# A change to a kernel

A Trainium2 kernel in raw Bass. Each change is traced through the code before it is run; then its result is given, and at the end why.

## The inputs

From the reference program:

~~~python
kernel_name = 'mk_vit_tower_postln_d4_tok_img768_r4_2fa9ba'
~~~

The reference program's inputs, by name, type and shape:

~~~text
x: float32 [64, 3, 96, 96]
L0_tok_W_proj: float32 [192, 768]
L0_tok_b_proj: float32 [192]
L0_attn_W_up: float32 [192, 576]
L0_attn_conv_w: float32 [288, 1, 4]
L0_attn_conv_b: float32 [288]
L0_attn_Wq: float32 [288, 288]
L0_attn_Wk: float32 [288, 288]
L0_attn_Wv: float32 [288, 288]
L0_attn_Wi: float32 [864, 8]
L0_attn_bi: float32 [8]
L0_attn_Wf: float32 [864, 8]
L0_attn_bf: float32 [8]
L0_attn_norm_w: float32 [288]
L0_attn_skip: float32 []
L0_attn_W_down: float32 [288, 192]
L0_ffn_w_in: float32 [1024, 192]
L0_ffn_g_in: float32 [192]
L0_ffn_w_out: float32 [192, 512]
L0_ffn_g_out: float32 [512]
L1_attn_w_qkv: float32 [576, 192]
L1_attn_b_qkv: float32 [576]
L1_attn_w_proj: float32 [192, 192]
L1_attn_b_proj: float32 [192]
L1_attn_projection: float32 [64, 16]
L1_ffn_ln1_g: float32 [192]
L1_ffn_ln1_b: float32 [192]
L1_ffn_qkv_w: float32 [192, 576]
L1_ffn_qkv_b: float32 [576]
L1_ffn_proj_w: float32 [192, 192]
L1_ffn_proj_b: float32 [192]
L1_ffn_ln2_g: float32 [192]
L1_ffn_ln2_b: float32 [192]
L1_ffn_gate_w: float32 [192, 8]
L1_ffn_w1: float32 [8, 192, 768]
L1_ffn_b1: float32 [8, 768]
L1_ffn_w2: float32 [8, 768, 192]
L1_ffn_b2: float32 [8, 192]
L2_attn_W_mem: float32 [192, 204]
L2_attn_conv_k: float32 [4, 1, 204]
L2_attn_W_q: float32 [192, 768]
L2_attn_theta_d_raw: float32 [1, 1, 12, 16, 4]
L2_attn_decay_slopes: float32 [12]
L2_attn_score_scale: float32 [12]
L2_attn_tanh_scale: float32 [12]
L2_attn_W_re: float32 [12, 16, 96]
L2_attn_W_im: float32 [12, 16, 96]
L2_attn_norm_scale: float32 [1, 1, 12, 16]
L2_attn_gate_W: float32 [192, 12]
L2_attn_gate_b: float32 [12]
L2_attn_skip_down_W: float32 [192, 48]
L2_attn_skip_up_W: float32 [48, 1152]
L2_attn_highway_scale: float32 [1, 1, 12, 1]
L2_attn_out_W: float32 [576, 192]
L2_ffn_gate_w: float32 [16, 192]
L2_ffn_shared_wg: float32 [2, 192, 768]
L2_ffn_shared_wu: float32 [2, 192, 768]
L2_ffn_shared_wd: float32 [2, 768, 192]
L2_ffn_wg: float32 [16, 192, 768]
L2_ffn_wu: float32 [16, 192, 768]
L2_ffn_wd: float32 [16, 768, 192]
L3_attn_w_in: float32 [576, 192]
L3_attn_w_out: float32 [192, 192]
L3_ffn_router_w: float32 [192, 8]
L3_ffn_wi: float32 [8, 192, 768]
L3_ffn_wo: float32 [8, 768, 192]
~~~

## The kernel

This version passes the check below. Parts that the changes do not touch are left out, as marked.

~~~python
from contextlib import ExitStack
import concourse.bass as bass
from concourse import mybir
F32 = mybir.dt.float32
BF16 = mybir.dt.bfloat16
ALU = mybir.AluOpType
ACT = mybir.ActivationFunctionType
AX = mybir.AxisListType.X
AXY = mybir.AxisListType.XY
D = 192
CH = 96
IMG = 36
T = 3 * IMG
NT = 22
G = 2
NP = NT // G
C = G * T
BIG = 1e30
LN_EPS = 1e-5
EXP_LN = "natural_log_exp_and_others"
BLOCK = 128
MAXB = 51
TOK = 64 * IMG
DEPTH = (TOK + BLOCK - 1) // BLOCK
WAY = 4
FF = 512
LAST = D + 2
# ... lines 28 to 37 left out
    def then(self, ins, sem=None):
        if sem is None:
            self.n += 1
            ins.then_inc(self.chain, 1)
            self.eng.wait_ge(self.chain, self.n)
        else:
            ins.then_inc(sem, 1)
            self.eng.wait_ge(sem, self.now)
# ... lines 46 to 49 left out
class Stage:
    def __init__(self, nc, name, cst):
        self.nc, self.name, self.ctx = nc, name, ExitStack()
        self.psum, self.bank, self.cst = cst.get("psum"), 0, cst
        self.own, self.before = [], cst.get("semaphores", [])
# ... lines 55 to 60 left out
    def sb(self, name, shape, dt=F32):
        return self.ctx.enter_context(self.nc.sbuf_tensor(f"{self.name}_{name}", shape, dt))
# ... lines 63 to 89 left out
class Ahead:
    def __init__(self, nc, A, cst, plans):
        self.nc, self.ctx, self.cst = nc, ExitStack(), cst
        self.A, self.plans = A, plans
# ... lines 94 to 104 left out
    def sb(self, name, shape, dt=F32):
        return self.ctx.enter_context(self.nc.sbuf_tensor(f"ahead_{self.key}_{name}", shape, dt))
def bcast(ap, n):
    return bass.AP(tensor=ap.tensor, offset=ap.offset, ap=[[0, n]] + list(ap.ap))
# ... lines 109 to 140 left out
    def add(self, L, y, x=None):
# ... lines 142 to 174 left out
    for L in lanes:
        L.need(*need)
        L.settle()
        ins = make(L.u)
# ... lines 179 to 189 left out
    def add(self, L, y, x=None):
# ... lines 191 to 211 left out
def stage_tok(nc, A, h, cst):
    K = 768 // 128
    with Stage(nc, "tok", cst) as S:
# ... lines 215 to 217 left out
        py = S.ps([128, 4, 512])
        s_w, s_const, s_y, s_h = S.sems("w", "const", "y", "h")
        s_x = S.sems(*(f"x{p}" for p in range(NP)))
        with nc.Block() as block:
            @block.sync
            def _(sp):
                sp.dma_start(w[:], A["tok_w"].rearrange("(k p) n -> p k n", p=128)).then_inc(s_w, 16)
                for p in range(NP):
                    sp.dma_start(x[:, p].rearrange("p k n -> p (k n)"), A["x"][p]).then_inc(s_x[p], 16)
                    if p == 0:
                        sp.dma_start(b[:], bcast(A["tok_b"], T)).then_inc(s_w, 16)
# ... lines 229 to 233 left out
            def _(pe):
                pe.wait_ge(s_w, 32)
# ... lines 236 to 246 left out
            def _(dve):
                dve.wait_ge(s_w, 32)
                for t in range(NT):
                    dve.wait_ge(s_y, t + 1)
                    dve.tensor_tensor(h[:, t, :], py[0:T, t % 4, 0:D], b[:], ALU.add).then_inc(s_h, 1)
def clear_rows(sp, cst, half):
    shelves = cst["xs"].rearrange("(a p) n -> p a n", p=BLOCK)[:, half * 8 * DEPTH:(half + 1) * 8 * DEPTH + half]
# ... lines 254 to 263 stand in the diff
    wvT = S.sb("wvT", [CH, MC, INNER])
# ... lines 265 to 284 stand in the diff
        (wvT[:], A["ml_wvT"].rearrange("(k p) n -> p k n", p=CH)),
        (wgq[:], A["ml_wgq"].rearrange("(k p) n -> p k n", p=128)),
# ... lines 287 to 299 stand in the diff
def stage_mlstm(nc, A, h, cst):
    NH, DH, INNER, MC = 8, 36, 288, 3
# ... lines 302 to 319 stand in the diff
        gf = S.sb("gf", [NH, 6, C])
        gm = S.sb("gm", [128, C])
        thr = S.sb("thr", [T, G, NH])
        dd = S.sb("dd", [T, G, 2, 4 * T])
        cc = S.sb("cc", [T, G, 2, 4 * T])
# ... lines 325 to 343 stand in the diff
        with nc.Block() as block:
            @block.sync
            def _(sp):
                S.arrived(sp, s_w)
# ... lines 348 to 350 left out
            def _(pool):
                def products(p):
                    pool.wait_ge(c_xs, MC * (p + 1))
                    pool.wait_ge(c_sz, p + 1)
                    if p:
# ... lines 356 to 362 stand in the diff
                    pool.wait_ge(g_y, p + 1)
                    pool.wait_ge(g_m, 2 * p + 2)
                    for a in range(2):
                        r = slice(64 * a, 64 * a + NH)
                        ins = pool.tensor_tensor(right[r], gm[r, :].rearrange("p (u n) -> p u n", u=G).unsqueeze(2).broadcast_to([NH, G, 4, T]),
# ... lines 368 to 376 stand in the diff
                    spread_peaks(p)
                    if p in (5, 10):
                        pool.wait_ge(g_r, p + 1)
# ... lines 380 to 382 left out
            def _(pe):
                def turn(p):
                    if p:
                        pe.wait_ge(c_v, p)
# ... lines 387 to 428 stand in the diff
                    if p:
                        pe.wait_ge(c_e, 4 * p)
                    project(p, wq, 4, p_q, True)
                def keys(p):
                    if p:
                        pe.wait_ge(c_c, 4 * p)
                    project(p, wk, 6, p_k, False)
                def thresholds(p):
                    pe.wait_ge(g_t, p + 1)
                    for u in range(G):
                        ins = pe.transpose(bank(2)[0:T, u * NH:u * NH + NH], gf[:, 5, cols(u)], ident[0:NH, 0:NH])
                    ins.then_inc(p_t, 1)
                def scores(p):
# ... lines 442 to 446 left out
                    if p + 1 < NP:
                        pe.wait_ge(c_xm, 2 * p + 4)
                        pe.wait_ge(c_z, 2 * p + 4)
# ... lines 450 to 464 left out
                def attend(p):
                    pe.wait_ge(c_v, p + 1)
                    for u in range(G):
                        for a in range(2):
# ... lines 469 to 471 left out
                            for j in range(4):
                                hd = 2 * j + a
                                ins = pe.matmul(bank(2 + u)[0:T, hd * 37:hd * 37 + 37], cc[:, u, a, j * T:j * T + T], vs[:, p % 2, u, hd, :],
                                                start=(a == 0 and j == 0), stop=True, skip_group_check=True)
                    ins.then_inc(p_o, 1)
                def turn_back(p):
# ... lines 478 to 485 stand in the diff
                    if p + 1 < NP:
# ... lines 487 to 516 stand in the diff
                up(1)
                thresholds(0)
                for p in range(NP):
                    more = p + 1 < NP
                    scores(p)
                    if more:
                        values(p + 1)
# ... lines 524 to 535 left out
                        bits.totals(pe)
                    if more:
                        thresholds(p + 1)
            @block.scalar
# ... lines 540 to 552 stand in the diff
                    if p:
                        act.wait_ge(g_y, p)
                    for m in range(MC):
                        act.wait_ge(c_conv, MC * p + m + 1)
                        act.activation(xs[:, m], xc[:, m], ACT.Silu).then_inc(c_xs, 1)
                    act.wait_ge(c_z, 2 * p + 2)
                    act.activation(sz[:], zr[:], ACT.Silu).then_inc(c_sz, 1)
# ... lines 560 to 570 left out
                def roots(p):
# ... lines 572 to 574 left out
                    act.activation(sm[:, 4], sm[:, 4], ACT.Exp, scale=-0.5).then_inc(n_root, 1)
                def gates(p):
                    act.wait_ge(g_f, p + 1)
                    act.activation(gf[:, 1], gf[:, 1], ACT.Exp, scale=-1.0).then_inc(g_e, 1)
                    act.wait_ge(g_e, p + 1)
                    act.activation(gf[:, 1], gf[:, 1], ACT.Ln, bias=1.0).then_inc(g_l, 1)
                def queries(p):
                    act.wait_ge(g_i, p + 1)
                    for i in range(2):
                        act.wait_ge(p_q, 2 * p + i + 1)
                        act.copy(qT[:, 2 * i:2 * i + 2], pair(4 + i, 2, 128)).then_inc(c_q, 1)
# ... lines 586 to 619 left out
            def _(dve):
                L, N = Chain(dve, g_line), Chain(dve, n_line)
                def conv(p):
                    if p:
                        dve.wait_ge(c_xs, MC * p)
                    by_image = lambda x, m: x[:, m].rearrange("p (g n) -> p g n", n=IMG)
                    for j in range(4):
                        for m in range(MC):
                            if j == 0:
                                dve.wait_ge(c_xm, 2 * p + 1 + m // 2)
                                ins = dve.tensor_scalar(xc[:, m], xm[:, m], cw[:, m, 3:4], cb[:, m:m + 1], ALU.mult, ALU.add)
                            else:
                                ins = dve.scalar_tensor_tensor(by_image(xc, m)[:, :, j:], by_image(xm, m)[:, :, 0:IMG - j], cw[:, m, 3 - j:4 - j],
                                                               by_image(xc, m)[:, :, j:], ALU.mult, ALU.add)
                            if j == 3:
                                ins.then_inc(c_conv, 1)
                        if j < 3:
                            Y.then(ins)
                def values(p):
                    dve.wait_ge(p_v, p + 1)
                    if p >= 2:
                        dve.wait_ge(p_o, p - 1)
# ... lines 642 to 649 stand in the diff
                    if p:
                        dve.wait_ge(g_r, p)
                    L.then(dve.scalar_tensor_tensor(gf[:, 2], gf[:, 0], 0.0, gf[:, 1], ALU.min, ALU.subtract))
                    L.then(dve.tensor_tensor_scan(gf[:, 3], first0[:], gf[:, 2], 0.0, ALU.mult, ALU.add))
                    L.then(dve.tensor_tensor(gf[:, 4], gf[:, 4], gf[:, 3], ALU.subtract))
                    dve.tensor_tensor_scan(gm[0:NH], firstneg[:], gf[:, 4], 0.0, ALU.add, ALU.max).then_inc(g_m, 1)
                    dve.tensor_copy(left[32:32 + NH], gf[:, 4])
                    dve.tensor_copy(left[96:96 + NH], gf[:, 4])
                    dve.wait_ge(g_m, 2 * p + 1)
                    dve.tensor_copy(gm[64:64 + NH], gm[0:NH]).then_inc(g_m, 1)
                    dve.scalar_tensor_tensor(gf[:, 5], gf[:, 3], -1.0, gm[0:NH], ALU.mult, ALU.subtract).then_inc(g_t, 1)
                def keys(p):
                    for i in range(2):
                        dve.wait_ge(p_k, 2 * p + i + 1)
                        dve.tensor_copy(kT[:, 2 * i:2 * i + 2], pair(6 + i, 2, 128)).then_inc(c_k, 1)
# ... lines 665 to 685 left out
                def normalise(p):
# ... lines 687 to 692 left out
                    N.then(dve.tensor_tensor(r, r, sm[:, 1], ALU.mult))
                    dve.tensor_tensor(hn[:], heads(2)[:, :, :, 0:DH], r.unsqueeze(3).broadcast_to([T, G, NH, DH]), ALU.mult).then_inc(c_hn, 1)
                def gated(p):
                    dve.wait_ge(p_hn, p + 1)
# ... lines 697 to 703 stand in the diff
                def settle(g):
                    dve.wait_ge(rest.root, g + 1)
                    for t in range(*rest.groups[g]):
                        rest.level(dve, t)
# ... lines 708 to 715 left out
                dve.wait_ge(s_w, 1)
                per = wv[:].rearrange("p k (h n) -> p (k h) n", n=DH)
                W = Chain(dve, s_mean)
                W.then(dve.tensor_reduce(wmean[:], per, AX, ALU.add))
                W.then(dve.tensor_scalar(wmean[:], wmean[:], 1.0 / DH, None, ALU.mult))
                dve.tensor_tensor(per, per, wmean[:].unsqueeze(2).broadcast_to([CH, MC * NH, DH]), ALU.subtract).then_inc(s_wv, 1)
# ... lines 722 to 734 stand in the diff
                conv(1)
                for p in range(NP):
                    more = p + 1 < NP
                    weigh(p)
                    if more:
                        values(p + 1)
# ... lines 741 to 777 left out
class BitWeights:
    SPOT = 500
    def __init__(self, S, cst):
        self.bufs, self.bank, self.K = cst["ahead"]["bf"], S.psum[:, 7, :], None
# ... lines 782 to 796 left out
    def scalar(self, act, i):
        w1, w2, rnd, wsc = self.bufs[0], self.bufs[1], self.bufs[7], self.bufs[9]
        act.wait_ge(self.scaled, 1)
        if i < 2:
            act.activation(w1[:, i], w1[:, i], ACT.Identity, bias=rnd[0:CH, 0:1], scale=wsc[0:CH, 2:3]).then_inc(self.rounded, 1)
        else:
            act.activation(w2[:], w2[:], ACT.Identity, bias=rnd[:, 0:1], scale=wsc[:, 3:4]).then_inc(self.rounded, 1)
# ... lines 804 to 828 left out
def stage_bitffn(nc, A, h, cst):
    TOP = 127.0 / 1e-5
    ident, side, half = cst["ident"], cst["side"], cst["half"]
    with Stage(nc, "bf", cst) as S:
# ... lines 833 to 841 left out
        SUM, PEAK, RSTD, RW, STEP, INV, SCALE, DEQ = range(8)
        groups = ((0, 4), (4, 10), (10, NT))
        rest = Rest(S, h, ((0, 8), (8, 18), (18, NT)))
        bank = lambda b: S.psum[:, b, :]
# ... lines 846 to 856 left out
        with nc.Block() as block:
# ... lines 858 to 974 left out
            def _(act):
# ... lines 976 to 981 left out
                def quantised(p):
                    act.wait_ge(v_qi, group_of(G * p) + 1)
                    for u in range(G):
                        t = G * p + u
                        act.activation(side[:, t, :], side[:, t, :], ACT.Identity, bias=rnd[0:T, 0:1],
                                       scale=first(SCALE, t, t + 1)).then_inc(a_xs, 1)
# ... lines 988 to 993 left out
                def gated(t):
# ... lines 995 to 999 left out
                    act.activation(sg[:, u], bank(2 * u + 1)[0:T, :], ACT.Silu, scale=first(DEQ, t, t + 1)).then_inc(a_sg, 1)
# ... lines 1001 to 1005 left out
                def requantised(t):
                    p, u = t // G, t % G
                    act.wait_ge(v_qm, p + 1)
                    act.activation(pg[:, p % 3, u], pg[:, p % 3, u], ACT.Identity, bias=rnd[0:T, 0:1],
                                   scale=second(SCALE, t, t + 1)).then_inc(a_ys, 1)
# ... lines 1011 to 1124 left out
def weights_performer(S, A):
    wqk = S.sb("wqk", [CH + 1, 2, 2 * D])
    wv = S.sb("wv", [CH + 1, 2, D])
    wo = S.sb("wo", [CH + 1, 2, D])
    proj = S.sb("proj", [CH, 128])
    bufs = (wqk, wv, wo, proj)
# ... lines 1131 to 1136 left out
    def __init__(self, S, h, groups, mv=None):
# ... lines 1138 to 1173 left out
def stage_performer(nc, A, h, cst):
    NH, DH, GR, M = 12, 16, 3, 64
    ident, same = cst["ident"], cst["same"]
    with Stage(nc, "pf", cst) as S:
        (wqk, wv, wo, proj) = cst["ahead"]["pf"]
        hT = S.sb("hT", [CH + 1, 2, 2, C])
# ... lines 1180 to 1189 left out
        bank = lambda b: S.psum[:, b, :]
# ... lines 1191 to 1194 left out
        def cols(u):
            return slice(u * T, u * T + T)
        with nc.Block() as block:
# ... lines 1198 to 1204 left out
            def _(pool):
                F = Chain(pool, s_fix)
# ... lines 1207 to 1213 left out
            def _(pe):
# ... lines 1215 to 1238 left out
                def values(p):
                    pe.wait_ge(c_q, p + 1)
                    for u in range(G):
                        for k in range(2):
                            n = CH + k
                            ins = pe.matmul(bank(BY)[0:T, u * D:u * D + D], hT[0:n, p % 2, k, cols(u)], wv[0:n, k, :],
                                            start=(k == 0), stop=(k == 1))
                    ins.then_inc(p_v, 1)
                def features(p, x, done):
                    for m in range(2):
                        for j in range(GR):
                            r = slice(32 * j, 32 * j + 32)
                            ins = pe.matmul(bank(j)[:, m * C:m * C + C], proj[r, :], x[r, m, :], start=(m == 0), stop=True,
                                            skip_group_check=True)
# ... lines 1253 to 1331 left out
            def _(act):
# ... lines 1333 to 1347 left out
                def values(p):
                    act.wait_ge(p_v, p + 1)
                    if p >= 2:
                        act.wait_ge(p_o, 2 * (p - 1))
                    for u in range(G):
                        flat = vz[:, p % 2, u].rearrange("p a b n -> p (a b n)").rearrange("p (a n) -> p a n", n=64)
                        for e in range(2):
                            src = bank(BY)[0:T, u * D:u * D + D].rearrange("p (a e n) -> p a e n", e=2, n=DH)[:, :, e, :]
                            ins = act.copy(flat[:, :, 48 * e:48 * e + DH], src)
                    ins.then_inc(c_v, 1)
# ... lines 1358 to 1446 left out
        ins = dve.bn_stats(self.st[:, t, :], self.src[:, t, :])
# ... lines 1448 to 1466 left out
def weights_attention(S, A):
    wqk = S.sb("wqk", [CH + 1, 2, 2 * D])
    wv = S.sb("wv", [CH + 1, 2, D])
# ... lines 1470 to 1473 left out
    bufs = (wqk, wv, wo, lg, lb, kmask)
# ... lines 1475 to 1479 left out
def stage_attention(nc, A, h, cst):
    NH, DH, GR = 12, 16, 3
    ident, smask, side = cst["ident"], cst["smask"], cst["side"]
    with Stage(nc, "at", cst) as S:
        (wqk, wv, wo, lg, lb, kmask) = cst["ahead"]["at"]
        r2 = S.sb("r2", [T, 3, NT])
        xn = S.sb("xn", [T, 2, G, D])
        hT = S.sb("hT", [CH + 1, 2, 2, C])
# ... lines 1488 to 1498 left out
        after = Rest(S, side, [(0, 8), (8, 16), (16, 20), (20, 22)], cst["mv"])
        bank = lambda b: S.psum[:, b, :]
# ... lines 1501 to 1504 left out
        def cols(u):
            return slice(u * T, u * T + T)
        with nc.Block() as block:
# ... lines 1508 to 1512 left out
            def _(pool):
                F = Chain(pool, s_fix)
# ... lines 1515 to 1527 left out
            def _(pe):
# ... lines 1529 to 1558 left out
                def values(p):
                    pe.wait_ge(c_q, p + 1)
                    for u in range(G):
                        for k in range(2):
                            n = CH + k
                            ins = pe.matmul(bank(BY)[0:T, u * D:u * D + D], hT[0:n, p % 2, k, cols(u)], wv[0:n, k, :],
                                            start=(k == 0), stop=(k == 1))
                    ins.then_inc(p_v, 1)
# ... lines 1567 to 1654 left out
            def _(act):
# ... lines 1656 to 1661 left out
                def queries(p):
                    act.wait_ge(p_q, p + 1)
                    act.activation(q[:, p % 2], bank(BY)[0:CH, 0:2 * C].rearrange("p (m n) -> p m n", m=2), ACT.Copy,
                                   scale=DH ** -0.5).then_inc(c_q, 1)
                def values(p):
                    act.wait_ge(p_v, p + 1)
                    for u in range(G):
                        flat = vz[:, p % 2, u].rearrange("p a b n -> p (a b n)").rearrange("p (a n) -> p a n", n=64)
                        for e in range(2):
                            src = bank(BY)[0:T, u * D:u * D + D].rearrange("p (a e n) -> p a e n", e=2, n=DH)[:, :, e, :]
                            ins = act.copy(flat[:, :, 48 * e:48 * e + DH], src)
                        ins.then_inc(c_v, 1)
# ... lines 1674 to 1778 left out
def choose(dve, chose, iota, picks, a, b, TOP, E):
    for x, y in ((a, min(b, NT - 1)), (NT - 1, b)):
        if x < y:
            rows = own(x)
# ... lines 1783 to 1789 left out
def send_rows(pool, cst, rows, TOP, tiles):
    for t in tiles:
        n = own(t)
        for c in range(TOP):
            at = bass.IndirectOffsetOnAxis(ap=cst["spots"][0:n, t, c:c + 1], axis=0)
# ... lines 1795 to 1824 left out
def make_route(kind):
# ... lines 1826 to 1829 left out
    def stage_route(nc, A, h, cst):
        ident, side, mv, gates, xT, spots, owner, place, mine = [
            cst[k] for k in "ident side mv gates xT spots owner place mine".split()]
        rows = xT[0:T].rearrange("p a n -> p (a n)")[:, 0:NT * LAST].rearrange("p (t n) -> p t n", n=LAST) if gelu else cst["hw"]
# ... lines 1834 to 1836 left out
        with Stage(nc, "rt_" + kind, cst) as S:
# ... lines 1838 to 1840 left out
            hT = S.sb("hT", [128, 2, 2, C])
# ... lines 1842 to 1846 left out
            both = S.sb("both", [T, NT, E]) if TOP == 2 else chose[:, :, 0]
# ... lines 1848 to 1864 left out
            with nc.Block() as block:
# ... lines 1866 to 1877 left out
                def _(pe):
# ... lines 1879 to 1888 left out
                    def logits(p):
# ... lines 1890 to 1894 left out
                        for u in range(G):
                            o, cols = (2 * p + u - groups[g][0]) * E, slice(u * T, (u + 1) * T)
# ... lines 1897 to 2035 left out
        self.rows = cst["ys"][first:first + self.TOP * TOK].rearrange("(c n) d -> n c d", c=self.TOP)
# ... lines 2037 to 2087 left out
DEEP = 3
# ... lines 2089 to 2097 left out
def make_blocks(kind):
# ... lines 2099 to 2110 left out
    def stage_blocks(nc, A, h, cst):
        ident, owner, place = cst["ident"], cst["owner"], cst["place"]
# ... lines 2113 to 2115 left out
        KY, KT = KEPT if last else 4, 2 * KEPT
# ... lines 2117 to 2126 left out
            to = S.sb("to", [128, KT], mybir.dt.uint32)
            at = S.sb("at", [128, 2, KT])
# ... lines 2129 to 2396 left out
                            dve.tensor_tensor(h[:, t, :], h[:, t, :], cst["side"][:, t, :], ALU.add)
# ... lines 2398 to 2401 left out
def stage_shared(nc, A, h, cst):
    HID, KC = 768, 6
    N, W = SHARED, 2 * BLOCK
    NC = TOK // W
    E, TOP, NB = 16, 2, block_count("swiglu")
    ident, xT = cst["ident"], cst["xT"]
    gates, spots, rows = cst["gates"], cst["spots"], cst["hw"]
    wg, iota, before, ones, upto, steps = [cst[k] for k in ("wgswiglu", "iota", "earlier", "ones", "upto", "steps")]
# ... lines 2410 to 2420 left out
        both = S.sb("both", [T, NT, E])
# ... lines 2422 to 2644 left out
    def then(self, ins):
        self.n += 1
        ins.then_inc(self.sem, 1)
        self.eng.wait_ge(self.sem, self.n)
def weights_spectral(S, A):
    NH, M, NM, ND = 12, 4, 204, 216
    F = D * M
# ... lines 2652 to 2654 left out
    wq = S.sb("wq", [CH, 2, F])
# ... lines 2656 to 2670 left out
    bufs = (wm, ck, wj, wq, wsd, wy, hws, wo, tri, ta, slope, dist, ssc, tsc, nsc, theta, wint, rt, ltw)
    gate = A["sp_wg"].rearrange("(k p) n -> p k n", p=CH)
# ... lines 2673 to 2682 left out
class SpectralWeights:
    STEPS = 15
    def __init__(self, S, cst):
        self.bufs, self.K = cst["ahead"]["sp"], None
# ... lines 2687 to 2695 left out
    def step(self, dve, i):
        NH, M, NM, LAT = 12, 4, 204, 48
        TH_MIN, TH_MAX = 0.001, 3.0
        (wm, ck, wj, wq, wsd, wy, hws, wo, tri, ta, slope, dist, ssc, tsc, nsc, theta, wint, rt, ltw) = self.bufs
# ... lines 2700 to 2742 left out
        elif i < self.STEPS:
            (r, g), v = ((64, 0), (0, 1))[(i - 11) // 2], (i - 11) % 2
            rows = slice(r, r + LAT)
# ... lines 2746 to 2748 left out
def stage_spectral(nc, A, h, cst):
    NH, DH, M, NM, ND = 12, 16, 4, 204, 216
    F = D * M
    HF = F // 2
    LAT = 48
    ident = cst["ident"]
    with Stage(nc, "sp", cst) as S:
        (wm, ck, wj, wq, wsd, wy, hws, wo, tri, ta, slope, dist, ssc, tsc, nsc, theta, wint, rt, ltw) = cst["ahead"]["sp"]
# ... lines 2757 to 2774 left out
        bank = lambda b: S.psum[:, b, :]
# ... lines 2776 to 2782 left out
        def cols(u):
            return slice(u * T, u * T + T)
# ... lines 2785 to 2788 left out
        with nc.Block() as block:
# ... lines 2790 to 2853 left out
            def _(pe):
# ... lines 2855 to 2917 left out
                def mixed(p, v, b0, done):
# ... lines 2919 to 2932 left out
                def values(p):
                    if p + 1 < NP:
                        pe.wait_ge(c_q, G * (p + 1) + 2)
                    mixed(p, 0, 4, p_yv)
# ... lines 2937 to 3158 left out
def stage_quantised(nc, A, h, cst):
    NH, DH, GR, HT = 12, 16, 3, NT * T
    ident, side = cst["ident"], cst["side"]
    hT = cst["xT"][0:CH]
    with Stage(nc, "qa", cst) as S:
# ... lines 3164 to 3198 left out
        bank = lambda b: S.psum[:, b, :]
# ... lines 3200 to 3207 left out
        def pair(p):
            return slice(p * C, p * C + C)
# ... lines 3210 to 3221 left out
        with nc.Block() as block:
# ... lines 3223 to 3268 left out
            def _(pe):
# ... lines 3270 to 3287 left out
                def values(p):
                    if p >= 2:
                        pe.wait_ge(c_v, p - 1)
                    for u in range(G):
                        o = p * C + u * T
                        for c in range(2):
                            ins = pe.matmul(bank(6 + p % 2)[0:T, u * D:u * D + D], hT[:, c, o:o + T], wi[:, c, 2 * D:3 * D],
                                            start=(c == 0), stop=(c == 1))
                    ins.then_inc(p_v, 1)
# ... lines 3297 to 3406 left out
            def _(act):
# ... lines 3408 to 3416 left out
                def values(p):
                    act.wait_ge(p_v, p + 1)
                    act.copy(tiles(side, p), bank(6 + p % 2)[0:T, 0:2 * D].rearrange("p (u n) -> p u n", u=G)).then_inc(c_v, 1)
                def scaled(x, i, done):
                    rows = x.shape[0]
# ... lines 3422 to 3521 left out
            def _(dve):
# ... lines 3523 to 3549 left out
                def whole(p):
# ... lines 3551 to 3554 left out
                    dve.tensor_scalar(own, q[:, :, pair(p)].rearrange("p m (a n) -> p m a n", n=IMG), ROUND, None,
                                      ALU.subtract).then_inc(c_z, 1)
                    for e in range(2):
                        dve.tensor_scalar(kz[:, p % 2, :, e, :], k[:, :, pair(p)], ROUND, kmask[:, e:e + 1], ALU.subtract,
                                          ALU.mult).then_inc(c_z, 1)
# ... lines 3560 to 3580 left out
                def rounded(p):
# ... lines 3582 to 3584 left out
                    dve.tensor_scalar(cT[:, p % 2], cf[:, :, pair(p)], ROUND, None, ALU.subtract).then_inc(c_cT, 1)
# ... lines 3586 to 3607 left out
                dve.wait_ge(s_w, 1)
# ... lines 3609 to 3634 left out
                dve.wait_ge(s_fix, 5)
# ... lines 3636 to 3672 left out
                for p in range(NP):
# ... lines 3674 to 3676 left out
                    if p:
                        dve.wait_ge(c_o, p)
                        largest(tm[:, 5, p - 1:p], cf[:, :, pair(p - 1)]).then_inc(s_tm, 1)
                dve.wait_ge(c_o, NP)
                largest(tm[:, 5, NP - 1:NP], cf[:, :, pair(NP - 1)]).then_inc(s_tm, 1)
# ... lines 3682 to 3689 left out
                for p in range(NP):
# ... lines 3691 to 3693 left out
                    largest(tm[0:CH, 6, p:p + 1], yf[:, :, pair(p)]).then_inc(s_tm, 1)
# ... lines 3695 to 3754 left out
def tower(nc, A, out, h_in=None):
    cst = {}
    with Stage(nc, "tower", cst) as S:
# ... lines 3758 to 3760 left out
        cst |= {"ident": S.sb("ident", [128, 128]), "same": S.sb("same", [T, 4, T]), "smask": S.sb("smask", [T, 4, T])}
        loaded = ["ident", "same", "smask"]
        cst["out"] = out
        cst["psum"] = S.ctx.enter_context(nc.psum_tensor("psum", [128, 8, 512], F32))
        cst["wide"] = S.sb("side", [128, NT, D])
        cst["side"] = cst["wide"][0:T]
        cst["xs"] = nc.dram_tensor("rows_in", ((16 * DEPTH + 1) * BLOCK, LAST), F32, kind="Internal").ap()
        cst["both"] = nc.dram_tensor("rows_shared", (TOK, D), F32, kind="Internal").ap()
# ... lines 3769 to 3779 left out
        s_c, s_z = S.sems("const", "zeros")
        cst["clean"], cst["zeros"] = S.sem("clean"), S.sb("zeros", [128, LAST])
# ... lines 3782 to 3788 left out
        with nc.Block() as block:
            @block.gpsimd
            def _(pool):
                pool.memset(cst["zeros"][:], 0.0).then_inc(s_z, 1)
# ... lines 3793 to 3815 left out
def layout(I):
    import numpy as np
    A = {}
# ... lines 3819 to 3824 left out
    same = n[:, None] // IMG == n[None, :] // IMG
    A["same"] = np.repeat(same[:, None, :], 4, 1)
    A["smask"] = np.repeat(np.where(same, 0.0, -BIG)[:, None, :], 4, 1)
    at = np.arange(C)
    A["first0"] = np.tile((at % IMG != 0) * 1.0, (8, 1))
    A["firstneg"] = np.tile(np.where(at % IMG == 0, -BIG, 0.0), (8, 1))
    left, right, pick = np.zeros((128, G, T)), np.zeros((128, G, 4, T)), np.zeros((128, 4, T))
    spare = list(range(8, 32)) + list(range(40, 64))
    for a in (0, 64):
        left[a:a + 8] = -1.0
        for j in range(4):
            right[a + 32 + 2 * j + a // 64, :, j] = 1.0
            pick[a + 2 * j + a // 64, j] = 1.0
        for i in range(3):
            left[a + spare[i]] = n // IMG == i
            right[a + spare[i]] = np.where(n // IMG == i, 0.0, -BIG)
        for i in range(1, IMG):
# ... lines 3842 to 3848 stand in the diff
    A["ml_wq"] = high(I["L0_attn_Wq"], 1)
    A["ml_wk"] = high(I["L0_attn_Wk"], 1)
    A["ml_wv"] = I["L0_attn_Wv"]
    A["ml_wqT"], A["ml_wkT"], A["ml_wvT"] = A["ml_wq"].T, A["ml_wk"].T, np.asarray(A["ml_wv"]).T
# ... lines 3853 to 3868 stand in the diff
    A["bf_gi"], A["bf_go"] = I["L0_ffn_g_in"], I["L0_ffn_g_out"]
    w, b = np.asarray(I["L1_attn_w_qkv"]).T, np.asarray(I["L1_attn_b_qkv"])
    A["pf_wqk"], A["pf_bqk"] = w[:, 0:384], b[None, 0:384]
    A["pf_wv"], A["pf_bv"] = w[:, 384:], b[None, 384:]
    A["pf_wo"], A["pf_bo"] = I["L1_attn_w_proj"].T, np.asarray(I["L1_attn_b_proj"])[None]
    pr = np.zeros((CH, 128), np.float32)
# ... lines 3875 to 3877 left out
    A["iota"] = np.tile(np.arange(16), (T, G, 1))
# ... lines 3879 to 3965 left out
    A = {k: nc.dram_tensor("in_" + k, v.shape, F32, kind="ExternalInput").ap() for k, v in arrays.items()}
# ... lines 3967 to 3971 left out
~~~

## The check

Each version is built for the chip and then run in the instruction-level simulator with its race detector on. The run must end, and the outputs must be finite and agree with the reference within bounds. A version can fail by a data race, a semaphore race, a deadlock, NaN or inf, wrong values, a read of memory that it has not written, or a refusal by the build. The simulator fills memory that was never written with NaN and refuses most reads of bytes that still belong to an earlier tile.

## Change 1, to the kernel above

~~~diff
--- before.py
+++ after.py
@@ -254,10 +254,10 @@
     sp.dma_start(shelves, cst["zeros"][:].unsqueeze(1).broadcast_to([128, 8 * DEPTH + half, LAST])).then_inc(cst["clean"], 16)
 def weights_mlstm(S, A):
     NH, DH, INNER, MC = 8, 36, 288, 3
-    wup = S.sb("wup", [CH, 2, 2 * INNER])
+    wup = S.sb("wup", [128, 2, 2 * MC * 128])
     wupT = S.sb("wupT", [CH, MC, D])
-    wq = S.sb("wq", [CH, MC, 512])
-    wk = S.sb("wk", [CH, MC, 512])
+    wq = S.sb("wq", [128, MC, 512])
+    wk = S.sb("wk", [128, MC, 512])
     wv = S.sb("wv", [CH, MC, INNER])
     wqT = S.sb("wqT", [128, 4, INNER])
     wkT = S.sb("wkT", [128, 4, INNER])
@@ -265,20 +265,20 @@
     wgq = S.sb("wgq", [128, 4, 128])
     wgk = S.sb("wgk", [128, 4, 128])
     wgv = S.sb("wgv", [CH, MC, 128])
-    wgx = S.sb("wgx", [CH + 1, 2, 128])
-    wd = S.sb("wd", [CH, MC, D])
-    cw = S.sb("cw", [CH, MC, 4])
-    cb = S.sb("cb", [CH, MC])
-    nw = S.sb("nw", [CH, MC])
-    skip = S.sb("skip", [CH, 1])
+    bif = S.sb("bif", [128, 1])
+    wd = S.sb("wd", [128, MC, D])
+    cw = S.sb("cw", [128, MC, 4])
+    cb = S.sb("cb", [128, MC])
+    nw = S.sb("nw", [128, MC])
+    skip = S.sb("skip", [128, 1])
     first0 = S.sb("first0", [NH, C])
     firstneg = S.sb("firstneg", [NH, C])
     left = S.sb("left", [128, C])
     right = S.sb("right", [128, G, 4, T])
     pick = S.sb("pick", [128, 4, T])
-    bufs = (wup, wupT, wq, wk, wv, wqT, wkT, wvT, wgq, wgk, wgv, wgx, wd, cw, cb, nw, skip, first0, firstneg, left, right, pick)
+    bufs = (wup, wupT, wq, wk, wv, wqT, wkT, wvT, wgq, wgk, wgv, bif, wd, cw, cb, nw, skip, first0, firstneg, left, right, pick)
     return bufs, [
-        (wup[:], A["ml_wup"].rearrange("(k p) n -> p k n", p=CH)),
+        (wup[:].rearrange("p k n -> p (k n)"), A["ml_wup"]),
         (wv[:], A["ml_wv"].rearrange("(k p) n -> p k n", p=CH)),
         (wqT[:], A["ml_wqT"].rearrange("(k p) n -> p k n", p=128)),
         (wkT[:], A["ml_wkT"].rearrange("(k p) n -> p k n", p=128)),
@@ -287,13 +287,13 @@
         (wgk[:], A["ml_wgk"].rearrange("(k p) n -> p k n", p=128)),
         (wgv[:], A["ml_wgv"].rearrange("(k p) n -> p k n", p=CH)),
         (wupT[:], A["ml_wupT"].rearrange("(k p) n -> p k n", p=CH)),
-        (wgx[CH:CH + 1, 1], A["ml_bif"]),
-        (wq[:], A["ml_wq"].rearrange("(k p) n -> p k n", p=CH)),
-        (wk[:], A["ml_wk"].rearrange("(k p) n -> p k n", p=CH)),
-        (wd[:], A["ml_wd"].rearrange("(k p) n -> p k n", p=CH)),
-        (cw[:], A["ml_cw"].rearrange("(k p) n -> p k n", p=CH)),
+        (bif[:], A["ml_bif"]),
+        (wq[:, 0:2], A["ml_wq"][0:256].rearrange("(k p) n -> p k n", p=128)), (wq[0:64, 2], A["ml_wq"][256:320]),
+        (wk[:, 0:2], A["ml_wk"][0:256].rearrange("(k p) n -> p k n", p=128)), (wk[0:64, 2], A["ml_wk"][256:320]),
+        (wd[:, 0:2], A["ml_wd"][0:256].rearrange("(k p) n -> p k n", p=128)), (wd[96:128, 2], A["ml_wd"][256:288]),
+        (cw[:], A["ml_cw"].rearrange("(k p) n -> p k n", p=128)),
         (cb[:], A["ml_cb"]), (nw[:], A["ml_nw"]),
-        (skip[:], bcast(A["ml_skip"], CH)),
+        (skip[:], bcast(A["ml_skip"], 128)),
         (first0[:], A["first0"]), (firstneg[:], A["firstneg"]),
         (left[:], A["ml_left"]), (right[:].rearrange("p u j n -> p (u j n)"), A["ml_right"]),
         (pick[:].rearrange("p j n -> p (j n)"), A["ml_pick"])]
@@ -302,18 +302,20 @@
     QS = DH ** -0.5
     ident = cst["ident"]
     with Stage(nc, "ml", cst) as S:
-        (wup, wupT, wq, wk, wv, wqT, wkT, wvT, wgq, wgk, wgv, wgx, wd, cw, cb, nw, skip, first0, firstneg,
+        (wup, wupT, wq, wk, wv, wqT, wkT, wvT, wgq, wgk, wgv, bif, wd, cw, cb, nw, skip, first0, firstneg,
          left, right, pick) = cst["ahead"]["ml"]
         wgm = S.sb("wgm", [CH, MC, 128])
         wmean = S.sb("wmean", [CH, MC * NH])
-        hT = S.sb("hT", [CH + 1, 2, 2, C])
-        xm = S.sb("xm", [CH, MC, C])
-        zr = S.sb("zr", [CH, MC, C])
-        xc = S.sb("xc", [CH, MC, C])
-        xs = S.sb("xs", [CH, MC, C])
-        sz = S.sb("sz", [CH, MC, C])
-        scale = S.sb("scale", [CH, 2, MC, C])
-        shift = S.sb("shift", [CH, 2, MC, C])
+        wgx = S.sb("wgx", [128, 2, 128])
+        wuv = S.sb("wuv", [128, 2, INNER])
+        hT = S.sb("hT", [128, 2, 2, C])
+        xm = S.sb("xm", [128, MC, C])
+        zr = S.sb("zr", [128, MC, C])
+        xc = S.sb("xc", [128, MC, C])
+        xs = S.sb("xs", [128, MC, C])
+        sz = S.sb("sz", [128, MC, C])
+        scale = S.sb("scale", [128, 2, MC, C])
+        shift = S.sb("shift", [128, 2, MC, C])
         vs = S.sb("vs", [T, 2, G, NH, DH + 1])
         qT = S.sb("qT", [128, 4, C])
         kT = S.sb("kT", [128, 4, C])
@@ -325,19 +327,19 @@
         hn = S.sb("hn", [T, G, NH, DH])
         sq = S.sb("sq", [T, G, NH, DH])
         sm = S.sb("sm", [T, 6, G, NH])
-        y = S.sb("y", [CH, MC, C])
+        y = S.sb("y", [128, MC, C])
         rest = Rest(S, h, ((0, 8), (8, 18), (18, NT)))
         bits = BitWeights(S, cst)
         bank = lambda b: S.psum[:, b, :]
-        (s_w, s_fix, s_mean, s_wv, p_wg, c_wgm, p_wgx, s_gate, p_A, c_A, p_up, c_xm, c_z, c_conv, c_xs, c_sz, g_y,
+        (s_w, s_fix, s_mean, s_wv, p_low, p_wuv, s_wuv, p_wg, c_wgm, p_wgx, s_gate, p_A, c_A, p_up, c_xm, c_z, c_conv, c_xs, c_sz, g_y,
          p_v, c_v, g_f, g_e, g_l, g_line, g_i, g_m, g_t, g_r, p_q, c_q, p_k, c_k, p_t, c_thr, p_d, c_e, p_s, c_c,
          p_o, n_sum, c_sq, n_line, n_var, n_ln, n_root, c_hn, p_hn, y_line, c_y, p_y, c_add) = S.sems(
-            *("w fix mean wv p_wg c_wgm p_wgx gate p_A c_A p_up c_xm c_z c_conv c_xs c_sz g_y "
+            *("w fix mean wv p_low p_wuv wuv p_wg c_wgm p_wgx gate p_A c_A p_up c_xm c_z c_conv c_xs c_sz g_y "
               "p_v c_v g_f g_e g_l g_line g_i g_m g_t g_r p_q c_q p_k c_k p_t c_thr p_d c_e p_s c_c "
               "p_o n_sum c_sq n_line n_var n_ln n_root c_hn p_hn y_line c_y p_y c_add").split())
         def cols(u):
             return slice(u * T, u * T + T)
-        def pair(b, n, rows=CH):
+        def pair(b, n, rows=128):
             return bank(b)[0:rows, 0:n * C].rearrange("p (m n) -> p m n", n=C)
         def heads(b):
             return S.psum[0:T, b:b + G, 0:NH * 37].rearrange("p u (h n) -> p u h n", n=37)
@@ -356,7 +358,7 @@
                         pool.wait_ge(g_r, p)
                     if p >= 2:
                         pool.wait_ge(c_y, p - 1)
-                    pool.tensor_tensor(scale[:, p % 2], sz[:], nw[:].unsqueeze(2).broadcast_to([CH, MC, C]), ALU.mult)
+                    pool.tensor_tensor(scale[:, p % 2], sz[:], nw[:].unsqueeze(2).broadcast_to([128, MC, C]), ALU.mult)
                     F.then(pool.tensor_scalar(shift[:, p % 2], xs[:], skip[:, 0:1], None, ALU.mult))
                     pool.tensor_tensor(shift[:, p % 2], shift[:, p % 2], sz[:], ALU.mult).then_inc(g_y, 1)
                 def spread_peaks(p):
@@ -368,9 +370,7 @@
                                                  pick[r].unsqueeze(1).broadcast_to([NH, G, 4, T]), ALU.mult)
                     ins.then_inc(g_r, 1)
                 F = Chain(pool, s_fix)
-                F.then(pool.memset(hT[CH:CH + 1], 1.0))
                 F.then(pool.memset(vs[:], 1.0))
-                F.then(pool.memset(wgx[0:CH], 0.0))
                 bits.constants(pool)
                 for p in range(NP):
                     products(p)
@@ -387,42 +387,58 @@
                     for k in range(2):
                         for u in range(G):
                             o = k * C + u * T
-                            ins = pe.transpose(bank(0)[0:CH, o:o + T], h[:, 2 * p + u, k * CH:(k + 1) * CH], ident[0:T, 0:T])
+                            ins = pe.transpose(bank(0)[:, o:o + T], h[:, 2 * p + u, 64 * k:64 * k + 128], ident[0:T, 0:T])
                     ins.then_inc(p_A, 1)
                 def up(p):
                     pe.wait_ge(c_A, p + 1)
                     if p:
                         pe.wait_ge(c_v, p)
+                    def out(m):
+                        return bank((0, 1, 4)[m // 2])[:, m % 2 * C:m % 2 * C + C]
                     for m in range(2 * MC):
                         if p and m == 4:
                             pe.wait_ge(c_q, 2 * p - 1)
                             pe.wait_ge(g_i, p)
-                        o = m % 2 * C
-                        for k in range(2):
-                            ins = pe.matmul(bank((0, 1, 4)[m // 2])[0:CH, o:o + C], wup[:, k, m * CH:(m + 1) * CH], hT[0:CH, p % 2, k, :],
-                                            start=(k == 0), stop=(k == 1))
-                        if m % 2:
-                            ins.then_inc(p_up, 1)
+                        side = m in (2, 4, 5)
+                        pe.matmul(out(m), wup[:, side, m * 128:(m + 1) * 128], hT[:, p % 2, side, :],
+                                  start=(m % 2 == 0), stop=False, skip_group_check=True)
+                    for pair_of in ((0, 2), (1, 4), (3, 5)):
+                        for side, m in enumerate(pair_of):
+                            r = slice(64 - 64 * side, 128 - 64 * side)
+                            if m == 3:
+                                pe.wait_ge(p_low, p + 1)
+                            ins = pe.matmul(out(m), wup[r, 1 - side, m * 128:(m + 1) * 128], hT[r, p % 2, 1 - side, :],
+                                            start=False, stop=True, skip_group_check=True)
+                            if m in (1, 3, 5):
+                                ins.then_inc(p_up, 1)
+                            if m == 2:
+                                ins.then_inc(p_low, 1)
                 def values(p):
                     pe.wait_ge(c_xm, 2 * p + 2)
                     pe.wait_ge(c_z, 2 * p + 1)
                     for u in range(G):
                         if p:
                             pe.wait_ge(c_e, 4 * (p - 1) + u + 1)
-                        for k in range(MC):
-                            ins = pe.matmul(bank(u)[0:T, 0:INNER], xm[:, k, cols(u)], wv[:, k, :], start=(k == 0), stop=(k == MC - 1))
+                        pe.matmul(bank(u)[0:T, 0:INNER], hT[:, p % 2, u, cols(u)], wuv[:, u, :], start=True, stop=False)
+                    for u in range(G):
+                        r = slice(64 - 64 * u, 128 - 64 * u)
+                        ins = pe.matmul(bank(u)[0:T, 0:INNER], hT[r, p % 2, 1 - u, cols(u)], wuv[r, 1 - u, :], start=False, stop=True)
                     ins.then_inc(p_v, 1)
                 def project(p, w, b0, done, gate):
+                    def out(m):
+                        return bank(b0 + m // 2)[:, m % 2 * C:m % 2 * C + C]
                     for m in range(4):
-                        o = m % 2 * C
-                        for k in range(MC):
+                        for k in range(2):
                             pe.wait_ge(c_xs, MC * p + k + 1)
-                            ins = pe.matmul(bank(b0 + m // 2)[:, o:o + C], w[:, k, m * 128:(m + 1) * 128], xs[:, k, :],
-                                            start=(k == 0), stop=(k == MC - 1 and not (gate and m == 0)))
+                            pe.matmul(out(m), w[:, k, m * 128:(m + 1) * 128], xs[:, k, :], start=(m % 2 == 0 and k == 0), stop=False,
+                                      skip_group_check=True)
                         if gate and m == 0:
-                            for k in range(2):
-                                n = CH + k
-                                ins = pe.matmul(bank(b0)[:, 0:C], wgx[0:n, k, :], hT[0:n, p % 2, k, :], start=False, stop=(k == 1))
+                            pe.matmul(out(0), wgx[:, 0, :], hT[:, p % 2, 0, :], start=False, stop=False, skip_group_check=True)
+                            pe.matmul(out(0), wgx[64:128, 1, :], hT[64:128, p % 2, 1, :], start=False, stop=False, skip_group_check=True)
+                    pe.wait_ge(c_xs, MC * (p + 1))
+                    for m in (0, 2, 1, 3):
+                        r = slice(32 * (m // 2), 32 * (m // 2) + 32)
+                        ins = pe.matmul(out(m), w[r, 2, m * 128:(m + 1) * 128], xs[r, 2, :], start=False, stop=True, skip_group_check=True)
                         if m % 2:
                             ins.then_inc(done, 1)
                 def queries(p):
@@ -478,8 +494,9 @@
                     pe.wait_ge(c_hn, p + 1)
                     for u in range(G):
                         for m in range(MC):
-                            ins = pe.transpose(bank(2 + u)[0:CH, m * T:m * T + T],
-                                               hn[:, u].rearrange("p h n -> p (h n)")[:, m * CH:(m + 1) * CH], ident[0:T, 0:T])
+                            at = (0, 128, INNER - 128)[m]
+                            ins = pe.transpose(bank(2 + u)[:, m * T:m * T + T],
+                                               hn[:, u].rearrange("p h n -> p (h n)")[:, at:at + 128], ident[0:T, 0:T])
                     ins.then_inc(p_hn, 1)
                 def output(p):
                     pe.wait_ge(c_y, p + 1)
@@ -487,30 +504,36 @@
                         pe.wait_ge(c_q, 2 * p + 4)
                     for u in range(G):
                         for k in range(MC):
-                            ins = pe.matmul(bank(5)[0:T, u * D:u * D + D], y[:, k, cols(u)], wd[:, k, :], start=(k == 0), stop=(k == MC - 1))
+                            r = slice(96 if k == MC - 1 else 0, 128)
+                            ins = pe.matmul(bank(5)[0:T, u * D:u * D + D], y[r, k, cols(u)], wd[r, k, :], start=(k == 0), stop=(k == MC - 1))
                     ins.then_inc(p_y, 1)
                 turn(0)
                 pe.wait_ge(s_w, 1)
                 up(0)
                 for m in range(MC):
+                    to = min((m + 1) * 128, INNER)
                     for k in range(8):
                         wT, w = (wqT, wgq) if k < 4 else (wkT, wgk)
-                        pe.matmul(bank(2)[0:CH, m * 128:m * 128 + 128], wT[:, k % 4, m * CH:(m + 1) * CH], w[:, k % 4, :],
+                        pe.matmul(bank(2)[0:to - m * 128, m * 128:m * 128 + 128], wT[:, k % 4, m * 128:to], w[:, k % 4, :],
                                   start=(k == 0), stop=(k == 7))
                     for k in range(MC):
                         ins = pe.matmul(bank(3)[0:CH, m * 128:m * 128 + 128], wvT[:, k, m * CH:(m + 1) * CH], wgv[:, k, :],
                                         start=(k == 0), stop=(k == MC - 1))
                 ins.then_inc(p_wg, 1)
                 pe.wait_ge(s_wv, 1)
-                values(0)
+                for c in range(2):
+                    for m in range(MC):
+                        ins = pe.matmul(bank(6 + c)[:, 0:INNER], wupT[:, m, 64 * c:64 * c + 128], wv[:, m, :], start=(m == 0), stop=(m == MC - 1))
+                ins.then_inc(p_wuv, 1)
                 pe.wait_ge(c_wgm, 1)
                 for c in range(2):
                     for m in range(MC):
-                        ins = pe.matmul(bank(5)[0:CH, c * 128:c * 128 + 128], wupT[:, m, c * CH:(c + 1) * CH], wgm[:, m, :],
+                        ins = pe.matmul(bank(5)[:, c * 128:c * 128 + 128], wupT[:, m, 64 * c:64 * c + 128], wgm[:, m, :],
                                         start=(m == 0), stop=(m == MC - 1))
                 ins.then_inc(p_wgx, 1)
+                pe.wait_ge(s_wuv, 1)
+                values(0)
                 turn(1)
-                pe.wait_ge(s_fix, 3)
                 pe.wait_ge(s_gate, 1)
                 queries(0)
                 keys(0)
@@ -540,13 +563,13 @@
             def _(act):
                 def turned(p):
                     act.wait_ge(p_A, p + 1)
-                    act.copy(hT[0:CH, p % 2], pair(0, 2)).then_inc(c_A, 1)
+                    act.copy(hT[:, p % 2], pair(0, 2)).then_inc(c_A, 1)
                 def raised(p):
                     act.wait_ge(p_up, 3 * p + 1)
                     act.copy(xm[:, 0:2], pair(0, 2)).then_inc(c_xm, 1)
                     act.wait_ge(p_up, 3 * p + 2)
-                    act.copy(xm[:, 2], bank(1)[0:CH, 0:C]).then_inc(c_xm, 1)
-                    act.copy(zr[:, 0], bank(1)[0:CH, C:2 * C]).then_inc(c_z, 1)
+                    act.copy(xm[:, 2], bank(1)[:, 0:C]).then_inc(c_xm, 1)
+                    act.copy(zr[:, 0], bank(1)[:, C:2 * C]).then_inc(c_z, 1)
                     act.wait_ge(p_up, 3 * p + 3)
                     act.copy(zr[:, 1:3], pair(4, 2)).then_inc(c_z, 1)
                 def silu(p):
@@ -642,8 +665,8 @@
                     dve.tensor_copy(vs[:, p % 2, :, :, 0:DH], S.psum[0:T, 0:G, 0:INNER].rearrange("p u (h n) -> p u h n", n=DH)).then_inc(c_v, 1)
                 def forget(p):
                     dve.wait_ge(p_q, 2 * p + 1)
-                    L.then(dve.tensor_copy(gf[:, 0], bank(4)[64:64 + NH, 0:C]))
-                    dve.tensor_copy(gf[:, 4], bank(4)[0:NH, 0:C]).then_inc(g_i, 1)
+                    L.then(dve.tensor_scalar(gf[:, 0], bank(4)[64:64 + NH, 0:C], bif[64:64 + NH, 0:1], None, ALU.add))
+                    dve.tensor_scalar(gf[:, 4], bank(4)[0:NH, 0:C], bif[0:NH, 0:1], None, ALU.add).then_inc(g_i, 1)
                     dve.scalar_tensor_tensor(gf[:, 1], gf[:, 0], -1.0, gf[:, 0], ALU.mult, ALU.max).then_inc(g_f, 1)
                 def decay(p):
                     dve.wait_ge(g_l, p + 1)
@@ -697,7 +720,7 @@
                     dve.wait_ge(g_y, p + 1)
                     by_tile = lambda x: x.rearrange("p m (u n) -> p u m n", u=G)
                     for u in range(G):
-                        ins = dve.tensor_tensor(by_tile(y[:])[:, u], bank(2 + u)[0:CH, 0:MC * T].rearrange("p (m n) -> p m n", n=T),
+                        ins = dve.tensor_tensor(by_tile(y[:])[:, u], bank(2 + u)[:, 0:MC * T].rearrange("p (m n) -> p m n", n=T),
                                                 by_tile(scale[:, p % 2])[:, u], ALU.mult)
                     Y.then(ins)
                     dve.tensor_tensor(y[:], y[:], shift[:, p % 2], ALU.add).then_inc(c_y, 1)
@@ -722,13 +745,16 @@
                 conv(0)
                 dve.wait_ge(p_wg, 1)
                 dve.tensor_copy(wgm[:].rearrange("p m n -> p (m n)"), bank(3)[0:CH, 0:MC * 128]).then_inc(c_wgm, 1)
-                mixed = bank(2)[0:CH, 0:MC * 128].rearrange("p (m n) -> p m n", n=128)
+                mixed = bank(2)[:, 0:MC * 128].rearrange("p (m n) -> p m n", n=128)
+                dve.wait_ge(p_wuv, 1)
+                dve.tensor_copy(wuv[:], S.psum[:, 6:8, 0:INNER]).then_inc(s_wuv, 1)
                 for e in range(2):
-                    dve.tensor_copy(wq[:, :, 64 * e:64 * e + NH], mixed[:, :, 64 * e:64 * e + NH])
-                dve.wait_ge(s_fix, 3)
+                    dve.tensor_copy(wq[:, 0:2, 64 * e:64 * e + NH], mixed[:, 0:2, 64 * e:64 * e + NH])
+                    dve.tensor_copy(wq[0:32, 2, 64 * e:64 * e + NH], mixed[0:32, 2, 64 * e:64 * e + NH])
+                dve.wait_ge(p_wgx, 1)
+                dve.tensor_copy(wgx[:].rearrange("p k n -> p (k n)"), bank(5)[:, 0:2 * 128]).then_inc(s_gate, 1)
+                dve.wait_ge(s_fix, 1)
                 values(0)
-                dve.wait_ge(p_wgx, 1)
-                dve.tensor_copy(wgx[0:CH].rearrange("p k n -> p (k n)"), bank(5)[0:CH, 0:2 * 128]).then_inc(s_gate, 1)
                 forget(0)
                 decay(0)
                 keys(0)
@@ -3842,7 +3868,10 @@
             left[a + spare[i + 2]] = n % IMG == i
             right[a + spare[i + 2]] = np.where(n % IMG < i, -BIG, 0.0)
     A["ml_left"], A["ml_right"], A["ml_pick"] = left.reshape(128, C), right.reshape(128, -1), pick.reshape(128, -1)
-    A["ml_wup"] = I["L0_attn_W_up"]
+    ch = np.concatenate([np.arange(256), np.tile(np.arange(256, 288), 4)])
+    w = np.asarray(I["L0_attn_W_up"])
+    w = np.concatenate([w[:, ch], w[:, 288 + ch]], 1)
+    A["ml_wup"] = np.stack([w[0:128], w[64:192]], 1).reshape(128, -1)
     A["ml_wupT"] = np.asarray(I["L0_attn_W_up"])[:, 0:288].T
     def high(w, axis):
         return np.roll(spread(w, axis, 36, 64), 28, axis)
@@ -3853,16 +3882,17 @@
     g = np.zeros((864, 128), np.float32)
     g[:, 0:8] = I["L0_attn_Wi"]
     g[:, 64:72] = I["L0_attn_Wf"]
+    A["ml_wq"], A["ml_wk"] = [np.concatenate([w, w[256:288]]) for w in (A["ml_wq"], A["ml_wk"])]
     A["ml_wgq"] = high(g[0:288], 0)
     A["ml_wgk"] = high(g[288:576], 0)
     A["ml_wgv"] = g[576:]
     A["ml_wd"] = I["L0_attn_W_down"]
-    A["ml_cw"] = np.asarray(I["L0_attn_conv_w"]).reshape(288, 4)
-    A["ml_cb"] = np.asarray(I["L0_attn_conv_b"]).reshape(3, CH).T
-    A["ml_nw"] = np.asarray(I["L0_attn_norm_w"]).reshape(3, CH).T
+    A["ml_cw"] = np.asarray(I["L0_attn_conv_w"]).reshape(288, 4)[ch]
+    A["ml_cb"] = np.asarray(I["L0_attn_conv_b"]).reshape(288)[ch].reshape(3, 128).T
+    A["ml_nw"] = np.asarray(I["L0_attn_norm_w"]).reshape(288)[ch].reshape(3, 128).T
     A["ml_skip"] = np.asarray(I["L0_attn_skip"]).reshape(1)
-    A["ml_bif"] = np.zeros((1, 128), np.float32)
-    A["ml_bif"][0, 0:8], A["ml_bif"][0, 64:72] = I["L0_attn_bi"], I["L0_attn_bf"]
+    A["ml_bif"] = np.zeros((128, 1), np.float32)
+    A["ml_bif"][0:8, 0], A["ml_bif"][64:72, 0] = I["L0_attn_bi"], I["L0_attn_bf"]
     A["ones"] = np.ones((128, 128))
     A["bf_w1"] = I["L0_ffn_w_in"].T
     A["bf_w2"] = I["L0_ffn_w_out"].T
~~~

### Trace

1. The diff in order.
   - `weights_mlstm`: `wup` becomes [128,2,768]. `wq`, `wk`, `wd`, `cw`, `cb`, `nw` and `skip` grow to 128 partitions. `bif` [128,1] replaces `wgx` in the loads, and three loads are split.
   - `stage_mlstm` buffers: `wgx` and new `wuv` [128,2,288]. `hT`, `xm`, `zr`, `xc`, `xs`, `sz`, `scale`, `shift` and `y` get 128 rows. New semaphores are `p_low`, `p_wuv` and `s_wuv`. `pair` defaults to 128 rows.
   - Pool: two memsets go, so `s_fix` is 1 after `vs`.
   - PE: `turn`, `up` (banks 0, 1, 4), `values` (banks 0, 1), `project` (4, 5 or 6, 7), `turn_back` (2, 3), `output` (5), and a setup with `wuv` in banks 6, 7 and `values(0)` moved later.
   - ACT: full-row copies. DVE: `forget` adds `bif`, and the setup copies change.
   - `layout`: `ch` repeats channels 256..287 four times, and the arrays are reshaped.

2. Host shapes. `ch` has 256 + 128 = 384 entries. `w` is [192,768], and `np.stack([w[0:128], w[64:192]], 1)` is [128,2,768], which equals `wup` flattened. `ml_cw` has 384 rows = 3*128. `cb` and `nw` are [128,3]. `ml_wqT` is taken while `ml_wq` still has 288 rows, since the concatenation to 320 comes afterwards; [512,288] therefore fits `wqT`. Loads `[256:320]` give 64 rows. The arrays agree.

3. `up` coverage. `turn` makes side 0 = channels 0..127 and side 1 = channels 64..191. For m = 0, 1, 3 the full matmul uses side 0 and the remainder `r = 64..127` of side 1, channels 128..191. For m = 2, 4, 5 the full one uses side 1 and the remainder rows 0..63 of side 0. Each of the 192 channels enters once. `side` is a Python bool used as an index, with values 0 and 1.

4. Are the accumulation bits right? `start=(m % 2 == 0)` clears each bank at m = 0, 2, 4. The odd m finds its columns clear and overwrites, then the remainders add. No second start falls in an open bank. `project` starts only at even m with k = 0, with the same result. `values` opens one group per bank.

5. Can two row tiles write one bank together? The order of remainders is 0, 2, 1, 4, 3, 5. Bank 0 gets m = 0, 1, both from row 64. Bank 4 gets 4, 5, both from row 0. Bank 1 gets m = 2 (rows 0..63) and m = 3 (rows 64..127), the dangerous pair. Here m = 2 has `ins.then_inc(p_low, 1)` and m = 3 has `pe.wait_ge(p_low, p + 1)`: 1 for p = 0, 6 for p = 5, 11 for p = 10, one increment per trip. In `values`, u = 0 writes bank 0 from row 64 and u = 1 writes bank 1 from row 0. In the `project` tail, m = 0, 1 use rows 0..31 in b0, and m = 2, 3 use rows 32..63 in b0+1. Within one call of these three functions, other switches in one bank are between a full-height matmul and a partial one whose rows it covers. The row-tile rule in the Trainium skill's "PSUM — Partial Sum Buffer" concerns disjoint row tiles, and the only disjoint same-bank pair carries the wait.

6. `p_up` meaning. It reaches 3p+1 at m = 1, after m = 0; 3p+2 at m = 3, after m = 2; 3p+3 at m = 5, after m = 4. The skill page "TensorE: Matmul & The Clock Gate" states that MATMULs complete in program order, so each count covers its bank for `raised`.

7. Does delaying every `p_up` past the m = 4 wait deadlock? That wait needs `c_q >= 2p-1` and `g_i >= p`. `raised(p)` holds all three `p_up` waits in one function, so if ACT ran it before `queries(p-1)` the kernel before the change would already block. ACT `queries(p-1)` itself needs `g_i >= p`. A DVE `conv(p)` ahead of `forget(p-1)` would likewise close a cycle in the earlier version through `c_xm`. The printed start shows `forget(0)` before `conv(1)`. The delay adds no cycle.

8. PE and DVE setup. PE runs `up(0)`, `p_wg`, the wait on `s_wv`, `p_wuv`, the wait on `c_wgm`, `p_wgx`, the wait on `s_wuv`, then `values(0)`. DVE runs the `s_wv` work, `conv(0)`, the `p_wg` wait, `c_wgm`, the `p_wuv` wait, `s_wuv`, the `wq` copies, the `p_wgx` wait, `s_gate`, the `s_fix` wait at 1, then `values(0)`. Each wait is met by earlier work of the other engine. Pool's first chained memset meets `s_fix` 1 and covers `vs`; later increments only raise it. No printed wait for 3 remains. Name order in `S.sems` matches the tuple.

9. Banks in setup. `wuv` is accumulated in banks 6, 7 and read before `s_wuv`, while `keys(0)` writes them later. Bank 5 is read before `s_gate`, and `queries(0)` waits for it. Banks 0, 1 keep the `c_xm` and `c_z` waits in `values(0)`. `turn(1)` waits for `c_v` 1.

10. Gate algebra. `mixed` holds 128, 128 and 32 rows, since `to` is 288 for m = 2. DVE copies only `mixed[0:32, 2]`, so unwritten rows stay unread. `wq[0:32,2]` is the copy that columns of m = 0 use in the tail; rows 32..63 serve only columns from 256, which hold no gates. `wq[64:128,2]` is never written and never read. `wgx` side 0 full plus side 1 rows 64..127 covers all 192 channels. The bias, formerly the ones row, is added by `forget` from `bif[64:72]` and `bif[0:8]`, matching the host indices. A [P,1] SBUF scalar beside one PSUM input is legal.

11. `values` uses `wuv` = up-projection times the centred `wv`, ordered by `s_wv`. That is the same product, reassociated in fp32. It now reads `hT`: could `turned(p+2)` overwrite it? That copy waits for `p_A`, which PE raises after `values(p)`. The removed reader of `xm` loosens only PE; DVE `conv` as the other reader is guarded through `c_conv` in `silu`, whose order against `raised` is in left-out lines that the change does not touch.

12. Output. For m = 2, `at` is 160, so rows 96..127 are channels 256..287. `scale` and `shift` rows 96..127 hold the fourth copy of those channels, and `wd[96:128,2]` is loaded from 256:288. Rows 0..95 of that chunk mix channels but are finite and unread. Is a matmul operand from partition 96 legal? The TensorE page allows starts at 0/32/64/96, and 32 rows fit. This is the only printed matmul that starts there, so a builder check remains conceivable.

13. Space. `wup` grows 1536 bytes, `wuv` adds 2304, and `bif` is tiny; `wgx` moves from the ahead buffers to the stage. About 4 KiB is added; the total cannot be formed from the printed lines. `S.arrived` and the load counting are left out.

14. Weighing. No printed line gives a fault. The riskiest new access is the pair m = 2 and m = 3 in bank 1, closed by `pe.wait_ge(p_low, p + 1)`. Next are the partition-96 operand and the unseen space total. The forecast is a pass, with a build refusal the likeliest alternative.

Verdict before the run: it passes the check (chance of passing: 76 in 100).

### Result

The version passed the check. It also gave the right result on a Trainium2 chip.

## Why change 1 passed

A near version failed with a data race:

~~~text
PsumBankConflict: PSUM bank conflict (core 0): PE WRITE(psum) and the earlier PE WRITE(psum) both use PSUM bank 1, partitions 0-31, and nothing orders them: the earlier instruction is PE instruction #144 and engine PE is only synchronized with PE instructions through #136. PSUM collision: two Tensor Engine matmuls from different row tiles (stationary operands at SBUF partitions 0 and 64, tiling mode 64x128) write the same PSUM bank quadrant (partitions 0-127 and 0-127) without ordering. The PE array runs different row tiles of one tiling mode concurrently; on trn2 this is NRT error 1004 (PSUM_COLLISION) at 4 or more fp32 columns per matmul and silently wrong sums at 1-2 columns.
[cut]
~~~

From that version to this one:

~~~diff
--- before.py
+++ after.py
@@ -332,8 +332,8 @@
         bits = BitWeights(S, cst)
         bank = lambda b: S.psum[:, b, :]
-        (s_w, s_fix, s_mean, s_wv, p_wuv, s_wuv, p_wg, c_wgm, p_wgx, s_gate, p_A, c_A, p_up, c_xm, c_z, c_conv, c_xs, c_sz, g_y,
+        (s_w, s_fix, s_mean, s_wv, p_low, p_wuv, s_wuv, p_wg, c_wgm, p_wgx, s_gate, p_A, c_A, p_up, c_xm, c_z, c_conv, c_xs, c_sz, g_y,
          p_v, c_v, g_f, g_e, g_l, g_line, g_i, g_m, g_t, g_r, p_q, c_q, p_k, c_k, p_t, c_thr, p_d, c_e, p_s, c_c,
          p_o, n_sum, c_sq, n_line, n_var, n_ln, n_root, c_hn, p_hn, y_line, c_y, p_y, c_add) = S.sems(
-            *("w fix mean wv p_wuv wuv p_wg c_wgm p_wgx gate p_A c_A p_up c_xm c_z c_conv c_xs c_sz g_y "
+            *("w fix mean wv p_low p_wuv wuv p_wg c_wgm p_wgx gate p_A c_A p_up c_xm c_z c_conv c_xs c_sz g_y "
               "p_v c_v g_f g_e g_l g_line g_i g_m g_t g_r p_q c_q p_k c_k p_t c_thr p_d c_e p_s c_c "
               "p_o n_sum c_sq n_line n_var n_ln n_root c_hn p_hn y_line c_y p_y c_add").split())
@@ -406,8 +406,12 @@
                         for side, m in enumerate(pair_of):
                             r = slice(64 - 64 * side, 128 - 64 * side)
+                            if m == 3:
+                                pe.wait_ge(p_low, p + 1)
                             ins = pe.matmul(out(m), wup[r, 1 - side, m * 128:(m + 1) * 128], hT[r, p % 2, 1 - side, :],
                                             start=False, stop=True, skip_group_check=True)
                             if m in (1, 3, 5):
                                 ins.then_inc(p_up, 1)
+                            if m == 2:
+                                ins.then_inc(p_low, 1)
                 def values(p):
                     pe.wait_ge(c_xm, 2 * p + 2)
~~~

The easiest place to break was the remainder pass of `up`. In bank 1, m = 2 contracts rows 0..63 and m = 3 rows 64..127. Between them come only m = 1 (bank 0) and m = 4 (bank 4), and no full-height matmul or wait other than the one on `p_low`.

Two lines keep the order: `ins.then_inc(p_low, 1)` on m = 2 and `pe.wait_ge(p_low, p + 1)` before m = 3. There is one increment per trip, so the wait at 1, 6 or 11 (p = 0, 5, 10) can be met only by that trip's m = 2.

The near version differs in these lines and the semaphore's name. Its message reports two PE writes to PSUM bank 1, stationary operands at partitions 0 and 64, mode 64x128, nothing ordering them. It gives no loop indices; the pair is likely m = 2 and m = 3, which match in bank and rows.

The deciding rule comes from the message and the PSUM page: different row tiles of one tiling mode may not write one bank quadrant at the same time, and queue order does not prevent it.

This version passed the simulator and gave the right result on a chip.

The trace in hindsight. The forecast was right. Step 5 decided it, finding the m = 2 / m = 3 pair and the `p_low` wait.

Step 5 is false in "the only disjoint same-bank pair carries the wait". With `gate`, `project` writes `out(0)` from `wgx[64:128, 1, :]` and later from `w[0:32, 2, ...]`. Rows 64..127 and 0..31 are disjoint in the same bank, with no wait on the earlier matmul. Six full-height matmuls (m = 1, 2, 3, k = 0, 1) stand between, and the heights differ, 64 and 32 rows.

After the change every `p_up` of a trip comes behind the waits at m = 4. Steps 7 and 11 rested partly on left-out loop order. The result settles the doubts over deadlock, the partition-96 operand of `wd` and the space total.

To carry over. When a contraction is split into partial-height matmuls, list for each PSUM bank the start rows of its writers in issue order. Where two disjoint row tiles of one tiling mode meet there, look for a wait that covers the first, or an explicit drain, before the second.
